# A change to a kernel

A Trainium2 kernel in Tile for eight cores. Each change is traced through the code before it is run; then its result is given, and at the end why.

## The inputs

From the reference program:

~~~python
kernel_name = 'mk_cond_seq_d2_seqx_r4_d69f15'
~~~

The reference program's inputs, by name, type and shape, before any split over the cores:

~~~text
x: bfloat16 [16, 256, 256]
cond_1024: bfloat16 [16, 256]
condB_cfgscale: bfloat16 [16]
L0_cond_norm_in_w: bfloat16 [256]
L0_cond_pre_w: bfloat16 [256, 256]
L0_cond_harm_w: bfloat16 [256, 16]
L0_cond_harm_b: bfloat16 [256]
L0_cond_style_w: bfloat16 [256, 256]
L0_cond_merge_w: bfloat16 [256, 512]
L0_cond_merge_b: bfloat16 [256]
L0_cond_ffn_w1: bfloat16 [1024, 256]
L0_cond_ffn_b1: bfloat16 [1024]
L0_cond_ffn_w2: bfloat16 [256, 1024]
L0_cond_ffn_b2: bfloat16 [256]
L0_cond_norm_out_w: bfloat16 [256]
L1_cond_W_ada: bfloat16 [256, 256]
L1_cond_b_ada: bfloat16 [256]
L1_cond_ln1_g: bfloat16 [256]
L1_cond_ln1_b: bfloat16 [256]
L1_cond_Wqkv: bfloat16 [3072, 256]
L1_cond_qn_g: bfloat16 [64]
L1_cond_qn_b: bfloat16 [64]
L1_cond_kn_g: bfloat16 [64]
L1_cond_kn_b: bfloat16 [64]
L1_cond_Wout: bfloat16 [256, 1024]
L1_cond_mlp_g: bfloat16 [256]
L1_cond_mlp_b: bfloat16 [256]
L1_cond_Wgate: bfloat16 [8, 256]
L1_cond_fc1s: bfloat16 [8, 1024, 256]
L1_cond_b1s: bfloat16 [8, 1024]
L1_cond_fc2s: bfloat16 [8, 256, 1024]
L1_cond_b2s: bfloat16 [8, 256]
~~~

## The kernel

This version passes the check below.

~~~python
import numpy as np
import ml_dtypes
import concourse.bass as bass
from concourse import mybir
from concourse.libnrt import ArmIdentity, get_fabric
F32 = mybir.dt.float32
F16 = mybir.dt.float16
BF = mybir.dt.bfloat16
AF = mybir.ActivationFunctionType
OP = mybir.AluOpType
AX = mybir.AxisListType
ENG = mybir.EngineType
GROUPS = [list(range(8))]
CORES = ("core_a", "core_b", "hbm")
NPASS = 6
CAP = 96
NPC = 2
LAG = 12
RATE = 1
def input_shard_spec():
    return {
        "x": (CORES, None, None),
        "cond_1024": (CORES, None),
        "condB_cfgscale": (CORES,),
        "L1_cond_fc1s": (CORES, None, None),
        "L1_cond_fc2s": (CORES, None, None),
        "L0_cond_ffn_w1": (CORES, None),
        "L0_cond_ffn_w2": (None, CORES),
        "L1_cond_Wout": (None, CORES),
    }
def _bf(a):
    return np.ascontiguousarray(a).astype(ml_dtypes.bfloat16)
def _consts():
    p = np.arange(128)
    ident = np.eye(128, dtype=np.float32)
    cent = np.eye(128, dtype=np.float32) - (p[:, None] // 64 == p[None, :] // 64) / 64.0
    T = 256
    fold = np.zeros((T, T), np.float32)
    for t in range(T):
        for w in range(4):
            fold[min(t + w, T - 1), t] += 0.25
    fold = fold.reshape(2, 128, T).transpose(1, 0, 2).reshape(128, 2 * T)
    ones = np.ones((128, 128), np.float32)
    tri = (p[:, None] <= p[None, :]).astype(np.float32)
    sel = np.zeros((128, 160), np.float32)
    selT = np.zeros((16, 8, 128), np.float32)
    for t in range(8):
        for h in range(2):
            selT[2 * t + h, t, h * 64 : h * 64 + 64] = 0.125
    for h in range(2):
        sel[h * 64 : h * 64 + 64, 30 + h] = 1 / 64.0
    pos = (np.arange(T) / max(1, T - 1)).astype(np.float32)
    kf = np.arange(1, 9, dtype=np.float32)
    ang = (2.0 * np.pi * pos[:, None] * kf[None, :]).astype(np.float32)
    hst = np.stack([np.sin(ang), np.cos(ang)], -1).reshape(T, 16).astype(np.float32)
    hh = np.zeros((128, T), np.float32)
    hh[:16] = hst.T
    cb1 = np.concatenate([ident, fold, ones, hh], 1)
    iob = np.broadcast_to(np.arange(1, 129, dtype=np.float32), (128, 128))
    cb2 = np.concatenate([cent, tri, sel, iob], 1)
    r = (p % 16).astype(np.float64)
    thr0 = (r / 16)[:, None]
    cps = np.stack([-r * 16.0 ** -(k + 1) - 16.0 ** -(k + 1) + (r * 16.0 ** -(k + 2) if k < NPASS - 1 else 0) for k in range(NPASS)], 1)
    steps = np.broadcast_to(16.0 ** -(np.arange(NPASS) + 1.0), (128, NPASS))
    cf = np.concatenate([ident, thr0, cps, steps], 1).astype(np.float32)
    maskr = ((p % 16)[:, None] == np.arange(16)[None, :]).astype(np.float16)
    return _bf(cb1), _bf(cb2), _bf(selT.reshape(16, -1)), np.ascontiguousarray(cf), np.ascontiguousarray(maskr)
def kernel(tc, ins, outs):
    nc = tc.nc
    out = outs[0]
    PE, ACT, DVE, POOL, SP = nc.tensor, nc.scalar, nc.vector, nc.gpsimd, nc.sync
    cb1_np, cb2_np, st_np, cf_np, mr_np = _consts()
    cb1_d = nc.inline_tensor(cb1_np, name="cb1")
    cb2_d = nc.inline_tensor(cb2_np, name="cb2")
    st_d = nc.inline_tensor(st_np, name="selt")
    cf_d = nc.inline_tensor(cf_np, name="cf")
    mr_d = nc.inline_tensor(mr_np, name="maskr")
    with tc.sbuf_pool(name="keep", bufs=1) as kp:
        def K(shape, dt, name):
            return kp.tile(shape, dt, name=name)
        CB1 = K([128, cb1_np.shape[1]], BF, "CB1")
        CB2 = K([128, cb2_np.shape[1]], BF, "CB2")
        CF = K([128, cf_np.shape[1]], F32, "CF")
        MR = K([128, 16], F16, "MR")
        b2all = K([8, 256], BF, "b2all")
        EXPO = K([128, 3], F32, "EXPO")
        E6, E5, ONE = EXPO[:, 0:1], EXPO[:, 1:2], EXPO[:, 2:3]
        ONEH = K([128, 128], F16, "ONEH")
        VB = K([128, 24], F32, "VB")
        B1S = K([128, 64], F32, "B1S")
        tok = K([128, 4, 264], F32, "tok")
        gm = K([128, 4, 8], F32, "gm")
        GR = K([128, 512], F32, "GR")
        WALL = K([128, 8, 4096], BF, "WALL")
        tokn = K([128, 4, 256], BF, "tokn")
        IDB, ONES, HST = CB1[:, 0:128], CB1[:, 640:768], CB1[0:16, 768:1024]
        FOLD = CB1[:, 128:640].rearrange("p (k t) -> p k t", k=2)
        CENT, TRI = CB2[:, 0:128], CB2[:, 128:256]
        SEL = CB2[:, 256:416]
        IOTAB = CB2[:, 416 : 416 + CAP]
        IDF, THR0, CPS, STEP = CF[:, 0:128], CF[:, 128:129], CF[:, 129 : 129 + NPASS], CF[:, 129 + NPASS : 129 + 2 * NPASS]
        B1, B2, BADA, LG, LB, MG, MLB = VB[:, 0:8], VB[:, 8:10], VB[:, 10:12], VB[:, 12:14], VB[:, 14:16], VB[:, 16:18], VB[:, 18:20]
        QB = VB[:, 20:21]
        fpool = tc.sbuf_pool(name="fr", bufs=1)
        fp = fpool.__enter__()
        fwork = tc.sbuf_pool(name="fw", bufs=2)
        wk = [fwork.__enter__()]
        front = tc.psum_pool(name="ps", bufs=1)
        ps = front.__enter__()
        share = {
            "aTa": "a", "q0": "a", "aTb": "b", "q1": "b", "LA": "c", "k0": "c", "LB": "d", "k1": "d",
            "LC": "e", "vS0": "e", "LD": "f", "vS1": "f", "f1_n": "l", "oT0": "l", "f2_n": "m", "oT1": "m",
            "pre_n": "o", "hn0": "o", "sty_n": "p", "hn1": "p", "gate": "q", "x11": "q",
        }
        def T(shape, dt, name):
            return fp.tile(shape, dt, name=name, tag=share.get(name, name))
        def W(shape, dt, tag, bufs=None):
            return wk[0].tile(shape, dt, name=tag, tag=tag, bufs=bufs)
        def A(shape=(128, 512), dt=F32):
            return ps.tile(list(shape), dt, name="A", tag="A", bufs=7)
        vpa = T([10, 128], BF, "vpa")
        vpb = T([22, 128], BF, "vpb")
        vpc = T([64, 128], BF, "vpc")
        cfgb = T([128, 2], BF, "cfgb")
        wrow = [T([128, 256], BF, f"wrow{b}") for b in range(2)]
        sE = T([128, 512], BF, "sE")
        b2row = T([128, 264], BF, "b2row")
        harm = T([128, 2, 16], BF, "harm")
        wg_n = T([8, 256], BF, "wg_n")
        SELTt = T([128, 1024], BF, "SELT")
        gains = T([16, 2, 64], BF, "gains")
        SELT = SELTt[:].rearrange("p (t m) -> p t m", t=8)
        xt = T([128, 4, 256], BF, "xt")
        def vec(eng, tile_, row, key, n):
            eng.dma_start(out=tile_[row : row + n, :], in_=ins[key][:].rearrange("(c p) -> c p", p=128))
        def row(eng, dst, key):
            eng.dma_start(out=dst, in_=ins[key][:].rearrange("(o d) -> o d", o=1))
        def load_w(eng, name, key, ot, inn, pat="(t p) i -> p t i"):
            t = T([128, ot, inn], BF, name)
            eng.dma_start(out=t[:], in_=ins[key].rearrange(pat, p=128))
            return t
        TABLE = "natural_log_exp_and_others"
        ACT.preload_act_table_set(TABLE)
        pid = SP.partition_id()
        for t_ in wrow + [b2row, SELTt]:
            DVE.memset(t_[:], 0.0)
        w1p = T([128, 256], BF, "w1p")
        w2p = T([128, 2, 128], BF, "w2p")
        wop = T([128, 2, 128], BF, "wop")
        qkvp = T([128, 3, 256], BF, "qkvp")
        vec(POOL, vpa, 6, "L0_cond_harm_b", 2)
        vec(POOL, vpa, 4, "L0_cond_norm_in_w", 2)
        vec(POOL, vpa, 8, "L0_cond_norm_out_w", 2)
        POOL.dma_start(out=vpa[0:4, :], in_=ins["cond_1024"][:, :].rearrange("b (c p) -> (b c) p", p=128))
        SP.dma_start(out=xt[:], in_=ins["x"][:, :, :].rearrange("b (j p) d -> p (b j) d", p=128))
        SP.dma_start(out=CB1[:], in_=cb1_d[:, :])
        SP.dma_start(out=harm[:], in_=ins["L0_cond_harm_w"].rearrange("(t p) i -> p t i", p=128))
        pre_n = load_w(SP, "pre_n", "L0_cond_pre_w", 2, 256)
        sty_n = load_w(SP, "sty_n", "L0_cond_style_w", 2, 256)
        SP.dma_start(out=cfgb[:], in_=ins["condB_cfgscale"][:].partition_broadcast(128))
        SP.dma_start(out=w1p[:], in_=ins["L0_cond_ffn_w1"][:, :])
        SP.dma_start(out=w2p[:], in_=ins["L0_cond_ffn_w2"].rearrange("(t p) i -> p t i", p=128))
        SP.dma_start(out=wg_n[:], in_=ins["L1_cond_Wgate"][:, :])
        SP.dma_start(out=CB2[:], in_=cb2_d[:, :])
        SP.dma_start(out=qkvp[:].rearrange("p i (o d) -> p i o d", o=1), in_=ins["L1_cond_Wqkv"].rearrange("(i r p) d -> p i r d", i=3, p=128)[:, :, bass.ds(pid, 1), :])
        SP.dma_start(out=wop[:], in_=ins["L1_cond_Wout"].rearrange("(t p) i -> p t i", p=128))
        vec(POOL, vpb, 0, "L0_cond_ffn_b1", 8)
        vec(POOL, vpb, 8, "L0_cond_ffn_b2", 2)
        vec(POOL, vpb, 10, "L1_cond_b_ada", 2)
        vec(POOL, vpb, 12, "L1_cond_ln1_g", 2)
        vec(POOL, vpb, 14, "L1_cond_ln1_b", 2)
        vec(POOL, vpb, 16, "L1_cond_mlp_g", 2)
        vec(POOL, vpb, 18, "L1_cond_mlp_b", 2)
        row(POOL, vpb[20:21, 0:64], "L1_cond_qn_b")
        row(POOL, vpb[20:21, 64:128], "L1_cond_qn_b")
        row(POOL, vpb[21:22, 0:64], "L1_cond_kn_g")
        row(POOL, vpb[21:22, 64:128], "L1_cond_kn_g")
        for b in range(2):
            row(POOL, wrow[b][1:2, :], "L0_cond_merge_b")
        row(POOL, b2row[0:1, 0:256], "L0_cond_ffn_b2")
        for i, k in enumerate(("qn_g", "kn_g")):
            POOL.dma_start(out=gains[:, i, :], in_=ins["L1_cond_" + k][:].partition_broadcast(16))
        mrg_n = load_w(SP, "mrg_n", "L0_cond_merge_w", 2, 512)
        ada_n = load_w(SP, "ada_n", "L1_cond_W_ada", 2, 256)
        f1_n = load_w(SP, "f1_n", "L1_cond_fc1s", 8, 256, "e (t p) i -> p (e t) i")
        f2_n = load_w(SP, "f2_n", "L1_cond_fc2s", 2, 1024, "e (t p) i -> p (e t) i")
        SP.dma_start(out=SELTt[0:16, :], in_=st_d[:, :])
        SP.dma_start(out=vpc[:], in_=ins["L1_cond_b1s"].rearrange("e (c p) -> (e c) p", p=128))
        SP.dma_start(out=b2all[:], in_=ins["L1_cond_b2s"][:, :])
        SP.dma_start(out=CF[:], in_=cf_d[:, :])
        SP.dma_start(out=MR[:], in_=mr_d[:, :])
        flip = [0]
        def evac(dst, src, eng=None, scale=None, bias=None):
            if eng is None:
                flip[0] ^= 1
                eng = "v" if flip[0] else "s"
            if eng == "v":
                if scale is None and bias is None:
                    DVE.tensor_copy(dst, src)
                elif bias is None:
                    DVE.tensor_scalar(dst, src, scale, None, OP.mult)
                elif scale is None:
                    DVE.tensor_scalar(dst, src, bias, None, OP.add)
                else:
                    DVE.tensor_scalar(dst, src, scale, bias, OP.mult, OP.add)
            else:
                if scale is None and bias is None:
                    ACT.copy(dst, src)
                else:
                    ACT.activation(dst, src, AF.Identity, bias=0.0 if bias is None else bias, scale=1.0 if scale is None else scale)
        def transpose_rows(dst, src, ot, kc, scale=None, rhs=None, t0=0):
            step = 8 if rhs is None else 4
            for c in range(kc):
                for g in range(0, ot, step):
                    n = min(step, ot - g)
                    pt = A([128, n, 128], BF if rhs is None else F32)
                    for i in range(n):
                        blk = src[:, t0 + g + i, c * 128 : (c + 1) * 128]
                        if rhs is None:
                            PE.transpose(pt[:, i, :], blk, IDB)
                        else:
                            PE.matmul(pt[:, i, :], lhsT=blk, rhs=rhs, start=True, stop=True)
                    evac(dst[:, c, g * 128 : (g + n) * 128], pt[:].rearrange("p n o -> p (n o)"), scale=None if scale is None else scale(c))
                    yield
        def transpose_cols(dst, src, kc):
            for g in range(0, kc, 4):
                n = min(4, kc - g)
                pt = A([128, n, 256], BF)
                for i in range(n):
                    for o in range(2):
                        PE.transpose(pt[:, i, o * 128 : (o + 1) * 128], src[:, o, (g + i) * 128 : (g + i + 1) * 128], IDB)
                evac(dst[:, g : g + n, 0:256], pt[:])
                yield
        def rsqrt(dst, src, eps_, op=OP.add, tmp=None):
            tmp = dst if tmp is None else tmp
            if op == OP.max:
                DVE.tensor_scalar(tmp, src, eps_, None, op)
                ACT.activation(tmp, tmp, AF.Ln)
            else:
                ACT.activation(tmp, src, AF.Ln, bias=(E6 if eps_ == 1e-6 else E5)[0 : tmp.shape[0], :])
            ACT.activation(dst, tmp, AF.Exp, scale=-0.5)
        POOL.memset(ONEH[:], 1.0)
        DVE.memset(EXPO[:, 0:1], 1e-6)
        DVE.memset(EXPO[:, 1:2], 1e-5)
        DVE.memset(EXPO[:, 2:3], 1.0)
        DVE.memset(sE[:], 1.0)
        XR = T([128, 2, 264], BF, "XR")
        WGT = XR[:, :, 256:264]
        DVE.memset(XR[:], 0.0)
        VA = T([128, 10], F32, "VA")
        COND, NIW, HB, NOW = VA[:, 0:4], VA[:, 4:6], VA[:, 6:8], VA[:, 8:10]
        gate = T([128, 2, 256], F32, "gate")
        preT = T([128, 2, 256], BF, "preT")
        styT = T([128, 2, 256], BF, "styT")
        mrgT = T([128, 4, 256], BF, "mrgT")
        OWN1 = T([128, 520], BF, "OWN1")
        OWN2 = T([128, 1032], BF, "OWN2")
        SH1 = T([128, 8, 520], BF, "SH1")
        SH2 = T([128, 8, 1032], BF, "SH2")
        condT = T([128, 2, 2], BF, "condT")
        tgb = T([128, 2, 2], BF, "tgb")
        rnt = T([128, 2], F32, "rnt")
        cfgh = T([128, 2], F32, "cfgh")
        omc = T([128, 2], F32, "omc")
        sh = T([128, 2, 2], F32, "sh")
        FS = T([128, 4096], BF, "FS")
        def prep_gate():
            ph = A([16, 256], BF)
            for o in range(2):
                PE.transpose(ph[:, o * 128 : (o + 1) * 128], harm[:, o, :], IDB)
            hwT = T([16, 256], BF, "hwT")
            DVE.tensor_copy(hwT[:], ph[:])
            nhb = T([128, 2], F32, "nhb")
            DVE.tensor_scalar(nhb[:], HB, -1.0, None, OP.mult)
            pg = A([128, 2, 256], F32)
            for c in range(2):
                PE.matmul(pg[:, c, :], lhsT=hwT[:, c * 128 : (c + 1) * 128], rhs=HST, start=True, stop=True)
            for c in range(2):
                ACT.activation(gate[:, c, :], pg[:, c, :], AF.Exp, bias=nhb[:, c : c + 1], scale=-1.0)
            ACT.activation(gate[:], gate[:], AF.Ln, bias=ONE)
            ACT.activation(gate[:], gate[:], AF.Exp, scale=-1.0)
            yield
            yield from transpose_rows(preT, pre_n, 2, 2, scale=lambda c: NIW[:, c : c + 1])
        def prep_target():
            yield from transpose_rows(styT, sty_n, 2, 2)
            ptg = A([128, 2, 2], F32)
            for m in range(2):
                for c in range(2):
                    PE.matmul(ptg[:, m, :], lhsT=styT[:, c, m * 128 : (m + 1) * 128], rhs=condT[:, c, :], start=(c == 0), stop=(c == 1))
            DVE.tensor_copy(tgb[:], ptg[:])
            tsqb = T([128, 2, 2], BF, "tsqb")
            ACT.activation(tsqb[:], ptg[:], AF.Square)
            pts = A([128, 2], F32)
            for c in range(2):
                PE.matmul(pts[:], lhsT=ONES, rhs=tsqb[:, c, :], start=(c == 0), stop=(c == 1))
            rsqrt(rnt[:], pts[:], 1e-24, OP.max, rnt[:])
            DVE.tensor_scalar(cfgh[:], cfgb[:], 2.0, -2.0, OP.min, OP.max)
            DVE.tensor_scalar(cfgh[:], cfgh[:], 0.5, None, OP.mult)
            DVE.tensor_scalar(omc[:], cfgh[:], -1.0, 1.0, OP.mult, OP.add)
            DVE.scalar_tensor_tensor(rnt[:], rnt[:], -1.0, cfgh[:], OP.mult, OP.mult)
            yield
        def prep_row():
            for b in range(2):
                pr = A([1, 256], F32)
                for c in range(2):
                    PE.matmul(pr[:], lhsT=tgb[:, c, b : b + 1], rhs=mrgT[:, 2 + c, :], start=(c == 0), stop=(c == 1))
                DVE.tensor_copy(wrow[b][0:1, :], pr[:])
            yield
        def prep_share():
            pw = A([128, 2, 8], BF)
            for c in range(2):
                PE.transpose(pw[:, c, :], wg_n[:, c * 128 : (c + 1) * 128], IDB[0:8, 0:8])
            for c in range(2):
                DVE.tensor_copy(XR[:, c, c * 128 : (c + 1) * 128], IDB)
            DVE.tensor_copy(XR[:, :, 256:264], pw[:])
            p1 = A([128, 4, 128], BF)
            for c in range(2):
                PE.transpose(p1[:, c, :], w1p[:, c * 128 : (c + 1) * 128], IDB)
            for o in range(2):
                PE.transpose(p1[:, 2 + o, :], w2p[:, o, :], IDB)
            for c in range(2):
                ACT.activation(OWN1[:, c * 128 : (c + 1) * 128], p1[:, c, :], AF.Copy, scale=NOW[:, c : c + 1])
            ACT.copy(OWN1[:, 256:512], p1[:, 2:4, :].rearrange("p n o -> p (n o)"))
            pg = A([128, 8], F32)
            for c in range(2):
                PE.matmul(pg[:], lhsT=w2p[:, c, :], rhs=WGT[:, c, :], start=(c == 0), stop=(c == 1))
            DVE.tensor_copy(OWN1[:, 512:520], pg[:])
            yield
            pq = A([128, 4, 128], F32)
            for i in range(2):
                for c in range(2):
                    PE.matmul(pq[:, 2 * i + c, :], lhsT=qkvp[:, i, c * 128 : (c + 1) * 128], rhs=CENT, start=True, stop=True)
            evac(OWN2[:, 0:512], pq[:].rearrange("p n o -> p (n o)"), "s")
            p2 = A([128, 4, 128], BF)
            for c in range(2):
                PE.transpose(p2[:, c, :], qkvp[:, 2, c * 128 : (c + 1) * 128], IDB)
            for o in range(2):
                PE.transpose(p2[:, 2 + o, :], wop[:, o, :], IDB)
            ACT.copy(OWN2[:, 512:1024], p2[:].rearrange("p n o -> p (n o)"))
            po = A([128, 8], F32)
            for c in range(2):
                PE.matmul(po[:], lhsT=wop[:, c, :], rhs=WGT[:, c, :], start=(c == 0), stop=(c == 1))
            DVE.tensor_copy(OWN2[:, 1024:1032], po[:])
            with tc.collective(replica_groups=GROUPS, shared_outs=[SH1[:], SH2[:]], sems=2) as cc:
                i0 = cc.remote_dma_broadcast_einops(SH1[:], OWN1[:], remote_sem=cc.sems[0], repeat="R p f -> S p R f")
                i1 = cc.remote_dma_broadcast_einops(SH2[:], OWN2[:], remote_sem=cc.sems[1], repeat="R p f -> S p R f")
                cc.wait_inc(cc.sems[0], i0, acquire=[SH1[:]])
                cc.wait_inc(cc.sems[1], i1, acquire=[SH2[:]])
            yield
        def prep_ffn():
            pvb = A([128, 22], BF)
            PE.transpose(pvb[:], vpb[:], IDB[0:22, 0:22])
            DVE.tensor_copy(VB[:, 0:22], pvb[:])
            b2c = T([128, 2], BF, "b2c")
            DVE.tensor_copy(b2c[:], B2)
            pb2 = A([1, 8], F32)
            for c in range(2):
                PE.matmul(pb2[:], lhsT=b2c[:, c : c + 1], rhs=WGT[:, c, :], start=(c == 0), stop=(c == 1))
            DVE.tensor_copy(b2row[0:1, 256:264], pb2[:])
            yield
        def prep_shift():
            sg = T([128, 2, 2], F32, "sg")
            ACT.activation(sg[:], condT[:], AF.Exp, scale=-1.0)
            DVE.tensor_scalar(sg[:], sg[:], 1.0, None, OP.add)
            DVE.reciprocal(sg[:], sg[:])
            sil = T([128, 2, 2], BF, "sil")
            DVE.tensor_tensor(sil[:], sg[:], condT[:], OP.mult)
            adaT = T([128, 2, 256], BF, "adaT")
            yield from transpose_rows(adaT, ada_n, 2, 2)
            psh = A([128, 2, 2], F32)
            for m in range(2):
                for c in range(2):
                    PE.matmul(psh[:, m, :], lhsT=adaT[:, c, m * 128 : (m + 1) * 128], rhs=sil[:, c, :], start=(c == 0), stop=(c == 1))
            lbb = T([128, 2], F32, "lbb")
            DVE.tensor_tensor(lbb[:], LB, BADA, OP.add)
            for m in range(2):
                DVE.tensor_scalar(sh[:, m, :], psh[:, m, :], lbb[:, m : m + 1], None, OP.add)
            yield
        def prep_gains():
            v_ = SELTt[0:16, :].rearrange("p (a d) -> p a d", d=64)
            for i in range(2):
                DVE.tensor_tensor(v_, v_, gains[:, i : i + 1, :].broadcast_to([16, 16, 64]), OP.mult)
            DVE.tensor_scalar(VB[:, 22:23], QB, VB[:, 21:22], 0.125, OP.mult, OP.mult)
            yield
        def prep_out():
            pvc = A([128, 64], BF)
            PE.transpose(pvc[:], vpc[:], IDB[0:64, 0:64])
            DVE.tensor_copy(B1S[:], pvc[:])
            yield
        def prep_fs(q):
            pt = A([128, 8, 128], BF)
            for i in range(8):
                if q < 2:
                    PE.transpose(pt[:, i, :], f1_n[:, i, q * 128 : (q + 1) * 128], IDB)
                else:
                    PE.transpose(pt[:, i, :], f2_n[:, i % 2, ((q - 2) * 4 + i // 2) * 128 : ((q - 2) * 4 + i // 2 + 1) * 128], IDB)
            yield
            DVE.tensor_copy(FS[:, q * 1024 : (q + 1) * 1024], pt[:].rearrange("p n o -> p (n o)"))
            yield
        def prep_expert():
            with tc.collective(replica_groups=GROUPS, shared_outs=[WALL[:]], sems=1) as cc:
                i0 = cc.remote_dma_broadcast_einops(WALL[:], FS[:], remote_sem=cc.sems[0], repeat="R p f -> S p R f")
                cc.wait_inc(cc.sems[0], i0, acquire=[WALL[:]])
        def background():
            pv = A([128, 10], BF)
            PE.transpose(pv[:], vpa[:], IDB[0:10, 0:10])
            DVE.tensor_copy(VA[:], pv[:])
            DVE.tensor_copy(condT[:].rearrange("p c b -> p b c"), COND.rearrange("p (b c) -> p b c", b=2))
            yield from prep_gate()
            yield "gate"
            yield from transpose_cols(mrgT, mrg_n, 4)
            yield from prep_target()
            yield from prep_row()
            yield "target"
            yield from prep_share()
            yield "share"
            yield from prep_ffn()
            yield from prep_shift()
            yield "ffn"
            yield from prep_fs(0)
            yield "fs0"
            yield from prep_fs(1)
            yield "fs1"
            yield from prep_fs(2)
            yield "fs2"
            yield from prep_fs(3)
            prep_expert()
            yield "expert"
            yield from prep_gains()
            yield from prep_out()
            yield "out"
        bg = background()
        done = set()
        def fill(n):
            for _ in range(n):
                done.add(next(bg, "end"))
        def need(name):
            while name not in done:
                fill(1)
        QA, QBB, QC, QD = (T([128, 2, 2, 512], BF, n) for n in ("LA", "LB", "LC", "LD"))
        xn = QA[:, 0].rearrange("p c (j d) -> p (c j) d", j=2)
        fT, gT, gsq, u, ysq, hT0 = QA[:, 1], QBB[:, 0], QBB[:, 1], QC[:, 0], QC[:, 1], QD[:, 0]
        aTs = [T([128, 4, 512], BF, n) for n in ("aTa", "aTb")]
        xT = T([128, 2, 512], BF, "xT")
        HB_ = (slice(0, 256), slice(256, 512))
        def lead():
            ssq, rx = (T([128, 4], F32, n) for n in ("ssq", "rx"))
            for j in range(4):
                jk = W([128, 256], BF, "jk")
                if j % 2 == 0:
                    ACT.activation(jk[:], xt[:, j, :], AF.Square, scale=1.0 / 16, accum_out=ssq[:, j : j + 1])
                else:
                    DVE.scalar_tensor_tensor(jk[:], xt[:, j, :], 1.0 / 256, xt[:, j, :], OP.mult, OP.mult, accum_out=ssq[:, j : j + 1])
            rsqrt(rx[:], ssq[:], 1e-6)
            for j in range(4):
                DVE.tensor_scalar(xn[:, j, :], xt[:, j, :], rx[:, j : j + 1], None, OP.mult)
            px = A([128, 2, 512], BF)
            for c in range(2):
                for j in range(4):
                    PE.transpose(px[:, c, j * 128 : (j + 1) * 128], xt[:, j, c * 128 : (c + 1) * 128], IDB)
            evac(xT[:], px[:], "v")
            for b in range(2):
                pf = A([128, 2, 256])
                for c in range(2):
                    for k in range(2):
                        PE.matmul(pf[:, c, :], lhsT=xn[:, 2 * b + k, c * 128 : (c + 1) * 128], rhs=FOLD[:, k, :], start=(k == 0), stop=(k == 1))
                evac(fT[:, :, HB_[b]], pf[:], "v" if b else "s")
            need("gate")
            for m in range(2):
                pz = A()
                for c in range(2):
                    PE.matmul(pz[:], lhsT=preT[:, c, m * 128 : (m + 1) * 128], rhs=fT[:, c, :], start=(c == 0), stop=(c == 1))
                DVE.tensor_tensor(gT[:, m, :].rearrange("p (b t) -> p b t", b=2), pz[:].rearrange("p (b t) -> p b t", b=2), gate[:, m : m + 1, :].broadcast_to([128, 2, 256]), OP.mult)
                if m:
                    DVE.tensor_tensor(gsq[:, m, :], gT[:, m, :], gT[:, m, :], OP.mult)
                else:
                    ACT.activation(gsq[:, m, :], gT[:, m, :], AF.Square)
            need("target")
            pqs, pd = A(), A()
            for c in range(2):
                PE.matmul(pqs[:], lhsT=ONES, rhs=gsq[:, c, :], start=(c == 0), stop=(c == 1))
            for b in range(2):
                for c in range(2):
                    PE.matmul(pd[:, HB_[b]], lhsT=tgb[:, c, b : b + 1].broadcast_to([128, 128]), rhs=gT[:, c, HB_[b]], start=(c == 0), stop=(c == 1))
            rg = W([128, 512], F32, "rg", 1)
            sc = W([128, 512], F32, "sc", 1)
            oms = W([128, 512], BF, "oms", 1)
            for b in range(2):
                DVE.tensor_scalar(rg[:, HB_[b]], pqs[:, HB_[b]], 1e-24, None, OP.max)
                ACT.activation(rg[:, HB_[b]], rg[:, HB_[b]], AF.Ln)
                ACT.activation(rg[:, HB_[b]], rg[:, HB_[b]], AF.Exp, scale=-0.5)
            pys_ = [A() for _ in range(2)]
            for m in range(2):
                for c in range(2):
                    PE.matmul(pys_[m][:], lhsT=mrgT[:, c, m * 128 : (m + 1) * 128], rhs=xT[:, c, :], start=(c == 0), stop=False)
            for b in range(2):
                h = HB_[b]
                DVE.scalar_tensor_tensor(sc[:, h], pd[:, h], rnt[:, b : b + 1], rg[:, h], OP.mult, OP.mult)
                DVE.tensor_scalar(oms[:, h], sc[:, h], omc[:, b : b + 1], None, OP.add)
                DVE.tensor_tensor(u[:, :, h], gT[:, :, h], oms[:, h].rearrange("p (o t) -> p o t", o=1).broadcast_to([128, 2, 256]), OP.mult)
            for b in range(2):
                DVE.tensor_scalar(sE[0:1, HB_[b]], sc[0:1, HB_[b]], -1.0, cfgh[0:1, b : b + 1], OP.mult, OP.add)
            need("share")
            for m in range(2):
                for c in range(2):
                    PE.matmul(pys_[m][:], lhsT=mrgT[:, 2 + c, m * 128 : (m + 1) * 128], rhs=u[:, c, :], start=False, stop=False)
            for m in range(2):
                for b in range(2):
                    PE.matmul(pys_[m][:, HB_[b]], lhsT=wrow[b][:, m * 128 : (m + 1) * 128], rhs=sE[:, HB_[b]], start=False, stop=(b == 1))
            for m in range(2):
                ACT.activation(ysq[:, m, :], pys_[m][:], AF.Square, scale=1.0 / 16)
            pr = A()
            for m in range(2):
                PE.matmul(pr[:], lhsT=ONES, rhs=ysq[:, m, :], start=(m == 0), stop=(m == 1))
            need("ffn")
            fill(1)
            ry = W([128, 512], BF, "oms", 1)
            ryf = W([128, 512], F32, "rg", 1)
            for b in range(2):
                rsqrt(ry[:, HB_[b]], pr[:, HB_[b]], 1e-6, tmp=ryf[:, HB_[b]])
            need("fs0")
            for b in range(2):
                h = HB_[b]
                fill(1)
                for m in range(2):
                    DVE.tensor_tensor(hT0[:, m, h], pys_[m][:, h], ry[:, h], OP.mult)
                need("fs1")
            need("ffn")
            ACT.preload_act_table_set("gelu_and_others")
            for m in range(8):
                pa = A()
                for c in range(2):
                    PE.matmul(pa[:], lhsT=SH1[:, m, c * 128 : (c + 1) * 128], rhs=hT0[:, c, :], start=(c == 0), stop=(c == 1))
                ACT.activation(aTs[m // 4][:, m % 4, :], pa[:], AF.Gelu, bias=B1[:, m : m + 1])
                fill(1)
            need("expert")
            ACT.preload_act_table_set(TABLE)
        def chain(b):
            x1, st, mv = (T([128, 2, w], F32, f"{n}{b}") for n, w in (("x1", 264), ("st", 6), ("mv", 2)))
            r1 = T([128, 2], F32, f"r1{b}")
            hn = T([128, 2, 256], BF, f"hn{b}")
            for n in range(2):
                pn = A([128, 264], F32)
                tt = slice(b * 256 + n * 128, b * 256 + (n + 1) * 128)
                PE.matmul(pn[:], lhsT=ONES, rhs=b2row[:], start=True, stop=False)
                for c in range(2):
                    PE.matmul(pn[:], lhsT=xT[:, c, tt], rhs=XR[:, c, :], start=False, stop=False)
                for k in range(8):
                    PE.matmul(pn[:], lhsT=aTs[k // 4][:, k % 4, tt], rhs=SH1[:, k, 256:520], start=False, stop=(k == 7))
                DVE.bn_stats(st[:, n, :], pn[:, 0:256])
                DVE.bn_aggr(mv[:, n, :], st[:, n, :])
                evac(x1[:, n, :], pn[:], "s")
            rsqrt(r1[:], mv[:, :, 1], 1e-5)
            for n in range(2):
                DVE.tensor_scalar(hn[:, n, :], x1[:, n, 0:256], mv[:, n, 0:1], r1[:, n : n + 1], OP.subtract, OP.mult)
            yield 1
            hT = T([128, 2, 256], BF, f"hT{b}")
            phn = A([128, 2, 256], BF)
            for c in range(2):
                for n in range(2):
                    PE.transpose(phn[:, c, n * 128 : (n + 1) * 128], hn[:, n, c * 128 : (c + 1) * 128], IDB)
            for c in range(2):
                evac(hT[:, c, :], phn[:, c, :], "v", scale=LG[:, c : c + 1], bias=sh[:, c, b : b + 1])
            yield 1
            qh = T([128, 8, 256], BF, f"q{b}")
            kh = T([128, 8, 256], BF, f"k{b}")
            def qk(tp):
                return (qh if tp < 4 else kh)[:, 2 * (tp % 4) : 2 * (tp % 4) + 2, :]
            pvar = ps.tile([128, 256], F32, name="V", tag="V", bufs=1)
            pvk = None
            sqs = []
            rB = T([128, 256], BF, f"rB{b}")
            rK = T([128, 2, 16], F32, f"rK{b}")
            def variance(tp):
                for i in range(2):
                    t = 2 * (tp % 4) + i
                    if tp < 4:
                        PE.matmul(pvar[:], lhsT=SEL[:, 30 - 2 * t : 158 - 2 * t], rhs=sqs[tp][:, i, :], start=(t == 0), stop=(t == 7))
                    else:
                        for n in range(2):
                            PE.matmul(pvk[:, n, 2 * t : 2 * t + 2], lhsT=sqs[tp][:, i, n * 128 : (n + 1) * 128], rhs=SEL[:, 30:32], start=True, stop=True)
            def scale_pair(tp):
                pb = A([128, 2, 256])
                for i in range(2):
                    PE.matmul(pb[:, i, :], lhsT=SELT[:, 2 * tp + i, :], rhs=rB[:], start=True, stop=True)
                v_ = qk(tp)
                DVE.tensor_tensor(v_, pb[:], v_, OP.mult)
                DVE.tensor_scalar(v_, v_, VB[:, 22:23], None, OP.add)
            for tp in range(8):
                wo_ = 0 if tp < 4 else 256
                pq = A([128, 2, 256])
                for i in range(2):
                    m = (tp % 4) * 2 + i
                    for c in range(2):
                        PE.matmul(pq[:, i, :], lhsT=SH2[:, m, wo_ + c * 128 : wo_ + (c + 1) * 128], rhs=hT[:, c, :], start=(c == 0), stop=(c == 1))
                evac(qk(tp), pq[:], "s")
                sq = W([128, 2, 256], BF, "sq", 4)
                DVE.tensor_tensor(sq[:], qk(tp), qk(tp), OP.mult)
                sqs.append(sq)
                if tp > 1:
                    variance(tp - 2)
                if tp == 5:
                    rBf = W([128, 256], F32, "rBf", 1)
                    rsqrt(rB[:], pvar[:], 1e-5, tmp=rBf[:])
                    pvk = ps.tile([128, 2, 16], F32, name="V", tag="V", bufs=1)
                    need("out")
                if tp > 6:
                    scale_pair(0)
                yield 1
            variance(6)
            vS = T([128, 2, 16, 66], BF, f"vS{b}")
            POOL.memset(vS[:, :, :, 64:66], 1.0)
            for n in range(2):
                for hf in range(2):
                    pvv = A([128, 8, 64], F32)
                    for c in range(2):
                        PE.matmul(pvv[:].rearrange("p (r h) d -> p r (h d)", r=4), lhsT=hT[:, c, n * 128 : (n + 1) * 128], rhs=SH2[:, 4 * hf : 4 * hf + 4, 512 + c * 128 : 640 + c * 128], start=(c == 0), stop=(c == 1))
                    evac(vS[:, n, hf * 8 : (hf + 1) * 8, 0:64], pvv[:])
                    if not n:
                        if not hf:
                            variance(7)
                            rsqrt(rK[:], pvk[:], 1e-5)
                        else:
                            scale_pair(1)
                    yield 1
            oS = T([128, 2, 1024], BF, f"oS{b}")
            Ps = {}
            def attend(t):
                s = [A([128, 2, 256]) for _ in range(2)]
                for mt in range(2):
                    for hh in range(2):
                        PE.matmul(
                            s[hh][:, mt, :],
                            lhsT=kh[hh * 64 : hh * 64 + 64, t, mt * 128 : (mt + 1) * 128],
                            rhs=qh[hh * 64 : hh * 64 + 64, t, :],
                            start=True, stop=True,
                        )
                P = W([128, 2, 2, 256], BF, "P", 3)
                for hh in range(2):
                    for mt in range(2):
                        ACT.activation(P[:, hh, mt], s[hh][:, mt, :], AF.Exp, scale=rK[:, mt, 2 * t + hh : 2 * t + hh + 1])
                Ps[t] = P
            def weigh(t):
                P = Ps[t]
                po = A([128, 2, 2, 66], F32)
                for nt in range(2):
                    for hh in range(2):
                        for mt in range(2):
                            PE.matmul(
                                po[:, nt, hh, :],
                                lhsT=P[:, hh, mt, nt * 128 : (nt + 1) * 128],
                                rhs=vS[:, mt, 2 * t + hh, :],
                                start=(mt == 0), stop=(mt == 1),
                            )
                rz = W([128, 2, 2, 1], F32, "rz", 3)
                DVE.reciprocal(rz[:], po[:, :, :, 64:65])
                for nt in range(2):
                    DVE.tensor_tensor(
                        oS[:, nt, t * 128 : (t + 1) * 128].rearrange("p (h d) -> p h d", h=2),
                        po[:, nt, :, 0:64], rz[:, nt, :, :].broadcast_to([128, 2, 64]), OP.mult)
            for t in range(8):
                attend(t)
                if t < 2:
                    scale_pair(t + 2)
                yield 1
                if t:
                    weigh(t - 1)
                    yield 1
            weigh(7)
            yield 1
            need("out")
            oT = T([128, 8, 256], BF, f"oT{b}")
            for t in range(0, 8, 4):
                pt = A([128, 4, 256], BF)
                for i in range(4):
                    for n in range(2):
                        PE.transpose(pt[:, i, n * 128 : (n + 1) * 128], oS[:, n, (t + i) * 128 : (t + i + 1) * 128], IDB)
                evac(oT[:, t : t + 4, :], pt[:])
                yield 1
            for n in range(2):
                pw_ = A([128, 264], F32)
                for t in range(8):
                    PE.matmul(pw_[:], lhsT=oT[:, t, n * 128 : (n + 1) * 128], rhs=SH2[:, t, 768:1032], start=(t == 0), stop=(t == 7))
                DVE.tensor_tensor(tok[:, 2 * b + n, :], pw_[:], x1[:, n, :], OP.add)
                yield 1
            B = slice(2 * b, 2 * b + 2)
            L = tok[:, B, 256:264]
            mx = T([128, 2, 1], F32, f"mx{b}")
            DVE.tensor_reduce(mx[:], L, AX.X, OP.max)
            ge = T([128, 2, 8], F32, f"ge{b}")
            DVE.tensor_tensor(ge[:], L, mx[:].broadcast_to([128, 2, 8]), OP.subtract)
            ACT.activation(ge[:], ge[:], AF.Exp)
            gs = T([128, 2, 1], F32, f"gs{b}")
            DVE.tensor_reduce(gs[:], ge[:], AX.X, OP.add)
            DVE.reciprocal(gs[:], gs[:])
            DVE.tensor_tensor(gm[:, B, :], ge[:], gs[:].broadcast_to([128, 2, 8]), OP.mult)
            grep = T([128, 2, 8, 16], F32, f"grep{b}")
            pgr = A([128, 2, 128], F32)
            for n in range(2):
                DVE.tensor_copy(grep[:, n], gm[:, 2 * b + n, :].rearrange("p (e o) -> p e o", o=1).broadcast_to([128, 8, 16]))
                PE.transpose(pgr[:, n, :], grep[:, n].rearrange("p e r -> p (e r)"), IDF)
            DVE.tensor_copy(GR[:, b * 256 : (b + 1) * 256], pgr[:].rearrange("p n t -> p (n t)"))
            for n in range(2):
                DVE.bn_stats(st[:, n, :], tok[:, 2 * b + n, 0:256])
                DVE.bn_aggr(mv[:, n, :], st[:, n, :])
            rsqrt(r1[:], mv[:, :, 1], 1e-5)
            for n in range(2):
                DVE.tensor_scalar(tokn[:, 2 * b + n, :], tok[:, 2 * b + n, 0:256], mv[:, n, 0:1], r1[:, n : n + 1], OP.subtract, OP.mult)
            yield 1
        order = tc.manual_schedule(engines={ENG.PE, ENG.Activation, ENG.DVE})
        order.__enter__()
        lead()
        c0, c1 = chain(0), chain(1)
        ahead = behind = 0
        live0 = live1 = True
        next(c0)
        next(c1)
        while live0 or live1:
            if live0:
                u = next(c0, "end")
                live0 = u != "end"
                ahead += u == 1
                fill(RATE)
            if (ahead >= LAG or not live0) and live1:
                live1 = next(c1, "end") != "end"
                ahead -= 1
                behind += 1
                fill(RATE)
        need("expert")
        order.__exit__(None, None, None)
        front.__exit__(None, None, None)
        fwork.__exit__(None, None, None)
        fpool.__exit__(None, None, None)
        with (
            tc.sbuf_pool(name="bk", bufs=1, reuse_waits="tile") as bp,
            tc.sbuf_pool(name="bw", bufs=2, reuse_waits="tile") as bw,
            tc.psum_pool(name="pt", bufs=1, reuse_waits="tile") as pq2,
        ):
            wk[0] = bw
            def Q(shape, dt=F32):
                return pq2.tile(list(shape), dt, name="Q", tag="Q", bufs=3)
            def T(shape, dt, name):
                return bp.tile(shape, dt, name=name)
            V16 = T([128, 512], F32, "V16")
            THR = T([128, 8], F32, "THR")
            every = T([128, 8, 4, 256], BF, "every")
            wal = [WALL[:, e] for e in range(8)]
            with tc.collective(replica_groups=GROUPS, shared_outs=[V16[:], THR[:], every[:]], sems=2 + NPC) as cc:
                i0 = cc.remote_dma_broadcast_einops(V16[:], GR[:], remote_sem=cc.sems[0], rearrange="R (S c) f -> S (R c) f", sizes={"c": 16})
                cc.wait_inc(cc.sems[0], i0, acquire=[V16[:]])
                base = T([128, NPASS + 1], F32, "base")
                part = T([128, NPASS + 1], F32, "part")
                thr = T([128, 1], F32, "thr")
                DVE.tensor_copy(base[:, 0:1], THR0)
                DVE.memset(part[:, 0:1], 0.0)
                for k in range(NPASS):
                    jk = W([128, 512], BF, "jv")
                    cnt = W([128, 1], F32, "cnt")
                    DVE.scalar_tensor_tensor(jk[:], V16[:], part[:, k : k + 1], base[:, k : k + 1].broadcast_to([128, 512]), OP.subtract, OP.is_ge, accum_out=cnt[:])
                    cm = W([128, 16], F16, "cm")
                    DVE.tensor_scalar(cm[:], MR[:], cnt[:], None, OP.mult)
                    pc = Q([128, 16])
                    PE.matmul(pc[:], lhsT=ONEH[:], rhs=cm[:], start=True, stop=True)
                    jn = W([128, 16], F32, "jn")
                    DVE.scalar_tensor_tensor(base[:, k + 1 : k + 2], base[:, k : k + 1], part[:, k : k + 1], CPS[:, k : k + 1], OP.add, OP.add)
                    DVE.scalar_tensor_tensor(jn[:], pc[:], 512.0, STEP[:, k : k + 1].broadcast_to([128, 16]), OP.is_ge, OP.mult, accum_out=part[:, k + 1 : k + 2])
                DVE.tensor_tensor(thr[:], base[:, NPASS : NPASS + 1], part[:, NPASS : NPASS + 1], OP.add)
                i1 = cc.remote_dma_broadcast_einops(THR[:], thr[:], remote_sem=cc.sems[1], repeat="R p f -> S p (R f)")
                cc.wait_inc(cc.sems[1], i1, acquire=[THR[:]])
                mskf = T([128, 4, 8], F32, "mskf")
                mskb = T([128, 4, 8], BF, "mskb")
                thb = THR[:].rearrange("p (o e) -> p o e", o=1).broadcast_to([128, 4, 8])
                DVE.tensor_tensor(mskb[:], gm[:], thb, OP.is_ge)
                DVE.tensor_tensor(mskf[:], gm[:], thb, OP.is_ge)
                ppos = Q([128, 4, 8])
                PE.matmul(ppos[:], lhsT=TRI, rhs=mskb[:], start=True, stop=False)
                for n in range(1, 4):
                    PE.matmul(ppos[:, n:4], lhsT=ONES, rhs=mskb[:, 0 : 4 - n], start=False, stop=(n == 3))
                pos = T([128, 4, 8], BF, "pos")
                DVE.tensor_tensor(pos[:], ppos[:], mskf[:], OP.mult)
                gmm = T([128, 4, 8], BF, "gmm")
                POOL.tensor_tensor(gmm[:], gm[:], mskf[:], OP.mult)
                acc = [pq2.tile([128, 2, 256], F32, name=f"acc{i}", tag=f"acc{i}", bufs=1) for i in range(2)]
                xsT, hg, STs, Ss = {}, {}, {}, {}
                def stage_a(e):
                    S = W([128, 4, CAP], BF, "S1", 3)
                    DVE.tensor_tensor(S[:], IOTAB.rearrange("p (o s) -> p o s", o=1).broadcast_to([128, 4, CAP]), pos[:, :, e : e + 1].broadcast_to([128, 4, CAP]), OP.is_equal)
                    px_ = Q([128, 2, CAP])
                    for c in range(2):
                        for n in range(4):
                            PE.matmul(px_[:, c, :], lhsT=tokn[:, n, c * 128 : (c + 1) * 128], rhs=S[:, n, :], start=(n == 0), stop=(n == 3))
                    xs = W([128, 2, CAP], BF, "xs", 2)
                    for c in range(2):
                        DVE.tensor_scalar(xs[:, c, :], px_[:, c, :], MG[:, c : c + 1], MLB[:, c : c + 1], OP.mult, OP.add)
                    xsT[e] = xs
                    Ss[e] = S
                    pst = Q([CAP, 4, 128], BF)
                    for n in range(4):
                        PE.transpose(pst[:, n, :], S[:, n, :], IDB)
                    ST = W([CAP, 512], BF, "ST", 3)
                    ACT.copy(ST[:], pst[:].rearrange("p n t -> p (n t)"))
                    STs[e] = ST
                def stage_b(e):
                    g = W([128, 8, CAP], BF, "hg", 2)
                    for hf in range(2):
                        ph_ = pq2.tile([128, 4, CAP], F32, name="H", tag="H", bufs=3)
                        for i in range(4):
                            m = hf * 4 + i
                            for c in range(2):
                                PE.matmul(ph_[:, i, :], lhsT=wal[e][:, c * 1024 + m * 128 : c * 1024 + (m + 1) * 128], rhs=xsT[e][:, c, :], start=(c == 0), stop=(c == 1))
                        hb = W([128, 4, CAP], F32, "hb", 2)
                        DVE.tensor_tensor(hb[:], ph_[:], B1S[:, e * 8 + hf * 4 : e * 8 + hf * 4 + 4].rearrange("p (m o) -> p m o", o=1).broadcast_to([128, 4, CAP]), OP.add)
                        ACT.activation(g[:, hf * 4 : hf * 4 + 4, :], hb[:], AF.Gelu_apprx_tanh)
                    hg[e] = g
                def stage_c(e):
                    py_ = Q([CAP, 257])
                    for k in range(8):
                        PE.matmul(py_[:, 0:256], lhsT=hg[e][:, k, :], rhs=wal[e][:, 2048 + k * 256 : 2048 + (k + 1) * 256], start=(k == 0), stop=(k == 7))
                    for n in range(4):
                        PE.matmul(py_[:, 256:257], lhsT=Ss[e][:, n, :], rhs=gmm[:, n, e : e + 1], start=(n == 0), stop=(n == 3))
                    wsl = W([CAP, 1], F32, "wsl", 2)
                    DVE.tensor_copy(wsl[:], py_[:, 256:257])
                    Y = W([CAP, 256], BF, "Y", 2)
                    evac(Y[:], py_[:, 0:256], "v" if e % 2 else "s", scale=wsl[:])
                    for n in range(4):
                        PE.matmul(acc[n // 2][:, n % 2, :], lhsT=STs[e][:, n * 128 : (n + 1) * 128], rhs=Y[:], start=False, stop=(e == 7 and n % 2 == 1))
                stage_a(0)
                stage_a(1)
                pgm = Q([8, 4, 128], BF)
                for n in range(4):
                    PE.transpose(pgm[:, n, :], gmm[:, n, :], IDB)
                gmT = T([8, 4, 128], BF, "gmT")
                ACT.copy(gmT[:], pgm[:])
                for n in range(4):
                    PE.matmul(acc[n // 2][:, n % 2, :], lhsT=gmT[:, n, :], rhs=b2all[:], start=(n % 2 == 0), stop=False)
                for e in range(8):
                    stage_b(e)
                    if e + 2 < 8:
                        stage_a(e + 2)
                    stage_c(e)
                FO = T([128, 4, 256], BF, "FO")
                for n in range(4):
                    DVE.tensor_tensor(FO[:, n, :], acc[n // 2][:, n % 2, :], tok[:, n, 0:256], OP.add)
                per = 4 // NPC
                ov = out[:, :, :].flatten_outer_dims().rearrange("(r j p) d -> p r j d", r=8, p=128)
                place = {}
                for q in range(512):
                    a_ = ArmIdentity(q, n=512)
                    place[(a_.node_id_4, a_.logical)] = a_.pa
                fab = get_fabric()
                for arm in tc.SwitchCoreId([ENG.Pool, ENG.SP, ENG.Activation]):
                    me = arm.logical % 8
                    root = place[(arm.node_id_4, arm.logical - me)]
                    mask = fab.get_dma_mask(arm.pa.rid, int(arm.pa.se_id), root.rid, int(root.se_id))
                    if me:
                        for q in range(NPC):
                            cc.remote_dma(every[:, me, q * per : (q + 1) * per, :], FO[:, q * per : (q + 1) * per, :], remote_sem=cc.sems[2 + q], pid=root.pnc, routing_id=root.rid, dma_engine_mask=mask)
                    else:
                        total = 0
                        for r in range(1, 8):
                            o = place[(arm.node_id_4, arm.logical + r)]
                            total += fab.get_dma_mask(o.rid, int(o.se_id), root.rid, int(root.se_id)).bit_count()
                        SP.dma_start(out=ov[:, 0], in_=FO[:])
                        for q in range(NPC):
                            cc.wait_inc(cc.sems[2 + q], total, acquire=[every[:, :, q * per : (q + 1) * per, :]])
                            for h, eng in ((0, SP), (1, ACT)):
                                lo, hi = (1, 4) if h == 0 else (4, 8)
                                for j in range(q * per, (q + 1) * per):
                                    eng.dma_start(out=ov[:, lo:hi, j], in_=every[:, lo:hi, j])
~~~

## The check

Each version is built for the chip and then run in the instruction-level simulator with its race detector on. The run must end, and the outputs must be finite and agree with the reference within bounds. A version can fail by a data race, a semaphore race, a deadlock, NaN or inf, wrong values, a read of memory that it has not written, or a refusal by the build. The simulator fills memory that was never written with NaN and refuses most reads of bytes that still belong to an earlier tile. Tile gives a tile its slot at its first write; tiles of one tag take their slots in the order in which the code first writes them, while other ready work may be reordered; a deadlock over slots is found when the kernel is built. The race detector takes semaphore waits and drains, with what follows from them, as order. Queue order serves between TensorE's matmuls and transposes, except in the row-tile case below; on another engine it does not order a compute instruction's write after an earlier compute instruction's read, whatever the distance. It also counts as data races, when nothing orders them, two engines on one PSUM bank and 32-partition quadrant, reads included; two matmuls from different row tiles of one tiling mode into one bank and quadrant; and two Pool instructions in which different Q7 cores both read or both write the same 16 partitions, the cores being counted from each operand's start partition. A wait on an engine's compute instruction covers its earlier compute instructions. Most reads of SBUF or PSUM bytes last written under another tensor's name are refused, padding included.

## Change 1, to the kernel above

~~~diff
--- before.py
+++ after.py
@@ -15,7 +15,7 @@
 NPASS = 6
 CAP = 96
 NPC = 2
-LAG = 12
+LAG = 9
 RATE = 1
 def input_shard_spec():
     return {
~~~

### Trace

1. The diff has one hunk: `LAG = 12` becomes `LAG = 9`. `LAG` is read only in `if (ahead >= LAG or not live0) and live1:`, so it sets how far `chain(1)` trails `chain(0)`. No shape or semaphore changes. Affected is the manual PE/ACT/DVE order around tags both chains use: PSUM `A` (7) and `V` (1), SBUF `sq` (4), `rBf` (1), `P` (3), `rz` (3), the shared `fr` tags, and the `flip` parity in `evac`.

2. Counting steps. Both chains take one `next` before the loop. After that, step 1 is `hT`, steps 2 to 9 are tp 0 to 7, steps 10 to 13 are the four `pvv` pieces, and step 14 is `attend(0)`. For t ≥ 1, `attend(t)` is step 13+2t and `weigh(t-1)` is step 14+2t. `weigh(7)` is 29, `oT` 30–31, `tok` 32–33, the tail 34. `ahead` first reaches 9 after c0 step 9, then drops by one per c1 step, so c1 step k follows c0 step k+8 (formerly k+11).

3. `V` has one slot. Could c1's `pvar` be first written before c0's `pvk` is finished? c0 writes `pvar` from step 4 and reads it at tp 5 (step 7). `pvk` starts at step 8 and is last read by `rsqrt(rK[:], pvk[:], 1e-5)` in step 10. c1's first `variance(0)` is its step 4, after c0 step 12. The read stands two c0 steps earlier in every engine's order, so the single slot is free in time.

4. `sq` with four slots: c0's last two tiles (tp 6, 7) are read by `variance(6)` and `variance(7)`, both in step 10. c1's tp 0 is its step 2, which follows c0 step 10. Thus none of c0's tiles is pending when c1 starts, and one chain alone holds about three. `rBf` is used at c0 step 7 and after c0 step 15, well apart.

5. `P` with three slots is the tight place. c1 `attend(0)` (step 14) comes after c0 step 22, `weigh(3)`; live are c0 P4 and c1 P0. c0 step 23 adds P5, making three. c1 step 15 is `attend(1)`, a fourth. Does its first `AF.Exp` wait for something stuck behind it? It needs P4's slot, read by `weigh(4)` at c0 step 24. That is a PE instruction standing behind c1's score matmuls, which do not read `P`. P4's exps lie earlier on ACT. PE can therefore pass on to `weigh(4)` while ACT waits.

6. That argument needs an `A` slot for `po` in `weigh(4)`. c1's blocked scores hold two of seven. P5's scores are freed by exps placed earlier on ACT, and `weigh(3)`'s `po` by earlier DVE work. Five slots are obtainable, so no cycle closes. Afterwards live are c1 P0, P5, c1 P1; `weigh(0)` frees one, `attend(6)` takes it, and c1 `attend(2)` waits for `weigh(5)` likewise. The last paired round, c0 27 with c1 19, has P6, c1 P2, P7 and c1 P3 waiting on `weigh(6)` at step 28: the same shape. At lag 12, `attend(7)` at c0 27 already met P6, c1 P0 and c1 P1 live before their `weigh`, so a fourth `P` waiting on a later PE read is buildable there too.

7. Shared `fr` tags: `q1` reuses `aTb` and `q0` reuses `aTa`. Both chains read `aTs` in the opening `next`, before the loop. `k1`, `vS1` and `oT1` replace `LB`, `LD` and `f2_n`, whose readers are in `lead()`, which ends with `need("expert")`. Lag does not reach these.

8. `SELT` and `VB[:, 22:23]` come from `prep_gains`. `need("out")` at c0 tp 5 precedes every `scale_pair`, and c1 is later still.

9. `evac` parity: `pvv` and `oT` copies may swap ACT and DVE. Both engines may read PSUM, as the Trainium skill's PSUM page states, and each `A` tile fills at most one 2 KiB bank; seven `A` plus one `V` make eight banks. `rz` is written and consumed within one DVE sequence.

10. Tail: once c0 ends, `not live0` lets c1 run alone; per-chain names end in `b`, so nothing collides, and arithmetic is unchanged. The riskiest access is the fourth `P` tile's exp, closed by `weigh` reading `Ps[t]` on PE without needing that exp. The forecast is a pass.

Verdict before the run: it passes the check (chance of passing: 94 in 100).

### Result

The version passed the check.

## Why change 1 passed

A near version deadlocked:

~~~text
concourse.bass_interp.DeadlockException: Deadlock detected!
Tile V_662 (needed by I-707, InstMatmult from kernel.py::578) is waiting for a slot of tag 'V' (without tag= or offset=, a tile's tag is its name) of pool 'ps' (bufs=1); all of that tag's slots are held by V_649.
Tile sq_705 (needed by I-706, InstTensorTensor from kernel.py::598) is waiting for a slot of tag 'sq' (without tag= or offset=, a tile's tag is its name) of pool 'fw' (bufs=4); all of that tag's slots are held by sq_671, sq_679, sq_687, sq_695.
If the tiles on a line above must be live at the same time, raise bufs= for their tag or give some of them another tag.
[cut]
~~~

From that version to this one:

~~~diff
--- before.py
+++ after.py
@@ -16,5 +16,5 @@
 CAP = 96
 NPC = 2
-LAG = 1
+LAG = 9
 RATE = 1
 def input_shard_spec():
~~~

The change holds because of the one-slot tag in `pvar = ps.tile([128, 256], F32, name="V", tag="V", bufs=1)`. Each chain uses it twice, for `pvar` and then for `pvk`, and last reads it in `rsqrt(rK[:], pvk[:], 1e-5)`, which is its step 10. With `LAG = 9`, c1 step k follows c0 step k+8, so c1's first `variance(0)` (step 4, tp 2) follows c0 step 12, two steps after the slot's last read.

With `LAG = 1` the chains run in lockstep: c1 step 4 comes right after c0 step 4. The message fits: I-707 is likely c1's `variance(0)` matmul, needing V_662 while c0's V_649 is held. V_649 is freed only after c0's tp 5 (step 7), whose PE work stands behind I-707 in the manual order. The four `sq` slots are likely held by c1 tp 0, c0 tp 1, c1 tp 1 and c0 tp 2. I-706, c1's tp 2 square, needs one, and c1's tp 0 tile is freed only by c1's `variance(0)`, which begins with I-707.

The rule is in the message: a tile waits for a slot of its tag. The order comes from `manual_schedule` and the loop over `LAG`.

On a chip. No chip run of this version is shown, and a pass in the simulator leaves that open.

The trace in hindsight. The decisive step is 3; its counts (`pvk` first written in c0 step 8, last read in step 10, c1's first `V` write after step 12) recount correctly, and step 4 covers the second tag in the near version's message. Two things are false. One is step 6's "the last paired round, c0 27 with c1 19". Pairing goes on to c0 34 with c1 26; c0 27 with c1 19 is only the last round in which both chains call `attend`. The other is step 1's count of the `flip` parity as affected, on which step 9 rests: after `lead()` the `evac` calls that use `flip` come in the same order at lags 12 and 9 (c0's four `pvv`, c1's four, c0's two `oT`, c1's two), so no copy swaps its engine. Step 5 omits `scale_pair(3)` in c1 step 15, whose `pb` adds an `A` tile and PE matmuls before `weigh(4)`; DVE can drain it without `P`. Step 10 names the fourth `P` as riskiest, while the near version failed at `V` and `sq`. The pass settles the doubts about slots of `P` and `A` for this build.

To carry over. When the lag between two interleaved chains under a manual engine order changes, find for each tag with few slots the step of the leading chain's last read and the step of the trailing chain's first write. Unless the tag has slots enough for the tiles of both chains that are live at the same time, the first must come earlier in the resulting interleave, or the wait must be met by work not queued behind it.
